# A change to a kernel

A Trainium2 kernel in raw Bass. Each change is traced through the code before it is run; then its result is given, and at the end why.

## The inputs

From the reference program:

~~~python
kernel_name = 'mk_vit_tower_d2_tok_img768_r4_ec25e6'
~~~

The reference program's inputs, by name, type and shape:

~~~text
x: float32 [16, 3, 96, 96]
L0_tok_ln1_g: float32 [768]
L0_tok_ln1_b: float32 [768]
L0_tok_W: float32 [768, 192]
L0_tok_b: float32 [192]
L0_tok_ln2_g: float32 [192]
L0_tok_ln2_b: float32 [192]
L0_tok_cls_token: float32 [192]
L0_tok_pos_embed: float32 [1, 37, 192]
L0_attn_log_slope: float32 [12]
L0_attn_Wq: float32 [192, 192]
L0_attn_Wk: float32 [192, 192]
L0_attn_Wv: float32 [192, 192]
L0_attn_Wo: float32 [192, 192]
L0_attn_Wg1: float32 [192, 16]
L0_attn_Wg2: float32 [16, 192]
L0_attn_ln_w: float32 [192]
L0_attn_ln_b: float32 [192]
L0_ffn_norm1_w: float32 [192]
L0_ffn_w_qkv: float32 [192, 1152]
L0_ffn_w_out: float32 [768, 192]
L0_ffn_norm2_w: float32 [192]
L0_ffn_w_router: float32 [192, 16]
L0_ffn_w_gate_up: float32 [16, 192, 768]
L0_ffn_w_down: float32 [16, 384, 192]
L1_attn_w_qkv: float32 [576, 192]
L1_attn_g_qkv: float32 [192]
L1_attn_w_proj: float32 [192, 192]
L1_attn_g_proj: float32 [192]
L1_ffn_gate_weight: float32 [8, 192]
L1_ffn_gate_bias: float32 [8]
L1_ffn_w1: float32 [8, 128, 192]
L1_ffn_w2: float32 [8, 192, 128]
L1_ffn_w3: float32 [8, 128, 192]
L1_ffn_sw1: float32 [128, 192]
L1_ffn_sw2: float32 [192, 128]
L1_ffn_sw3: float32 [128, 192]
~~~

## The kernel

This version passes the check below. Parts that the changes do not touch are left out, as marked.

~~~python
from contextlib import ExitStack
import numpy as np
import concourse.bass as bass
from concourse import mybir
ALU = mybir.AluOpType
ACT = mybir.ActivationFunctionType
AX = mybir.AxisListType
F32 = mybir.dt.float32
BF16 = mybir.dt.bfloat16
U32 = mybir.dt.uint32
IMAGES = 16
PATCHES = 36
SEQ = PATCHES + 1
PER_TILE = 3
ROWS = PER_TILE * SEQ
TILES = -(-IMAGES // PER_TILE)
GROUP = 3
GROUPS = TILES // GROUP
COLS = GROUP * ROWS
TOKENS = IMAGES * SEQ
E = 192
KH = E // 2
PD = 768
PCH = PD // 128
HEADS = 12
HD1 = E // HEADS
HD2 = 64
KV = 3
REP = HEADS // KV
EXPERTS0, FF0 = 16, 384
EXPERTS1, FF1 = 8, 128
MASKED = -1e30
MAGIC = 1.5 * 2.0 ** 23
RING = 4
BLOCK = 128
ASSIGNED = 2 * TOKENS
BLOCKS = (ASSIGNED + EXPERTS0 * (BLOCK - 1)) // BLOCK
OVERFLOW = BLOCKS - EXPERTS0
MORE = -(-TOKENS // BLOCK) - 1
SLOTS = BLOCKS * BLOCK
STAGES = {"first": range(EXPERTS0 + 3), "late": range(EXPERTS0 + 3, BLOCKS)}
CONST_PARTS = (("ident", 128), ("swap", 128), ("causal", ROWS), ("block", ROWS), ("ahead", ROWS),
# ... lines 43 to 46 left out
CONST_AT = {}
# ... lines 48 to 51 left out
CONST_WIDTH = _at
LN_PATCH, LN_EMBED, LN_H0, LN_DECAY, LN_H1, RMS_GQA, RMS_MOE, LN_H2, RMS_TERN, RMS_PROJ, LN_H3 = range(11)
NORMS = 11
NORM_ORDER = ([(LN_PATCH, g) for g in range(GROUPS)]
# ... lines 56 to 60 left out
EPS = {n: 1e-6 if n in (RMS_GQA, RMS_MOE) else 1e-5 for n in range(NORMS)}
def live_cols(g):
    return min(COLS, TOKENS - g * COLS)
class Semaphores(dict):
    def __init__(self, nc, ctx):
        super().__init__()
        self.nc, self.ctx = nc, ctx
    def __missing__(self, name):
        self[name] = self.ctx.enter_context(self.nc.semaphore(name))
        return self[name]
def vit_tower(nc, consts, patches, w_patch, ln1_gb, rows_e, pos_rows, cls_rows, slopes, wqk1, wv1, wo1, wg1, wg2,
              norm_cols, wqk2, wv2, wout2, wrouter0, w_gate_up, w_down, w_tern, g_tern, w_gate1, gate_bias,
              w13, w2, out):
    with ExitStack() as ctx:
        S = Semaphores(nc, ctx)
        def sb(name, shape, dt=F32):
            return ctx.enter_context(nc.sbuf_tensor(name, shape, dt))
        c_sb = sb("consts_sb", [128, CONST_WIDTH])
        xs_dram = nc.dram_tensor("xs_dram", (TOKENS, E), F32, kind="Internal").ap()
        ys_dram = nc.dram_tensor("ys_dram", (2 * TOKENS + SLOTS, E), F32, kind="Internal").ap()
# ... lines 81 to 97 left out
        UP_SLOTS, DOWN_SLOTS = 3, 4
        def const(name, rows=128):
            at, width = CONST_AT[name]
            return c_sb[0:rows, at:at + width]
# ... lines 102 to 117 left out
        def part(area, at, rows, pattern, **sizes):
            n = 1
            for size in sizes.values():
                n *= size
            return area[0:rows, at:at + n].rearrange(f"rows ({pattern}) -> rows {pattern}", **sizes)
# ... lines 123 to 143 left out
        PB = 3
        area_e = sb("area_e", [128, 2 * PB * HEADS * ROWS])
        p_buf = part(area_e, 0, ROWS, "s p n", s=PB, p=HEADS, n=ROWS)
# ... lines 147 to 155 left out
        nmax = sb("nmax", [ROWS, TILES, HEADS])
# ... lines 157 to 182 left out
        XB, YB = 4, 3
# ... lines 184 to 196 left out
        q_scale = sb("q_scale", [ROWS, TILES])
# ... lines 198 to 210 left out
        psum = [ctx.enter_context(nc.psum_tensor(f"slot{n}", [128, 2, 512], F32)) for n in range(RING)]
        def by_tile(slot, width=E, rows=ROWS):
            return slot[:].rearrange("p b (s x) -> p (b s) x", s=2)[0:rows, 0:GROUP, 0:width]
        def tile_cols(t):
            return slice(t * ROWS, (t + 1) * ROWS)
        def group_tiles(g):
            return range(g * GROUP, (g + 1) * GROUP)
        def gt(g):
            return slice(g * GROUP, (g + 1) * GROUP)
        def gcols(g, n=COLS):
            return slice(g * COLS, g * COLS + n)
        def on_tiles(ap, n=GROUP):
            return ap.unsqueeze(1).to_broadcast([ap.shape[0], n, ap.shape[1]])
        def along(ap, n):
            return ap.unsqueeze(2).to_broadcast([ap.shape[0], ap.shape[1], n])
        slot_of = {}
        ring = {"uses": 0, "freed": [[] for _ in range(RING)]}
        def take(pe, key, *freed_by):
            n = ring["uses"] % RING
            for s, value in ring["freed"][n]:
                pe.wait_ge(S[s], value)
            ring["freed"][n] = list(freed_by)
            ring["uses"] += 1
            slot_of[key] = psum[n]
            return psum[n]
        def nth(norm, g):
            return NORM_ORDER.index((norm, g)) + 1
        def late_needed(engine):
            used = engine.value_load(used_u[0:1, 0:1], min_val=0, max_val=OVERFLOW)
            return used > len(STAGES["first"]) - EXPERTS0
        block = ctx.enter_context(nc.Block())
        @block.tensor
        def _(pe):
            mm, tr = nc.tensor.matmul, nc.tensor.transpose
            def rows_to_columns(src, g, key, ready, *freed_by):
                slot = take(pe, key, *freed_by)
                for c in range(2):
                    for i, t in enumerate(group_tiles(g)):
                        last = tr(slot[0:KH, c, i * ROWS:(i + 1) * ROWS], src[:, t, c * KH:(c + 1) * KH],
                                  ident[0:ROWS, 0:ROWS])
                last.then_inc(S[ready], 1)
            def project_rows(lhs, w, g, key, ready, *freed_by):
                slot = take(pe, key, *freed_by)
                for i, t in enumerate(group_tiles(g)):
                    for c in range(2):
                        last = mm(by_tile(slot, w.shape[2])[:, i, :], lhs[:, c, tile_cols(t)], w[:, c, :],
                                  start=(c == 0), stop=(c == 1))
                last.then_inc(S[ready], 1)
# ... lines 259 to 303 left out
            def energies(t):
                for jp in range(2):
                    slot = take(pe, ("energy", t, jp), ("energy_decayed", 2 * t + jp + 1))
                    for m in range(3):
                        for b in range(2):
                            r = 32 * (2 * jp + b)
                            last = mm(slot[0:ROWS, b, m * ROWS:(m + 1) * ROWS], qk1[r:r + 32, 1, m, tile_cols(t)],
                                      qk1[r:r + 32, 0, m, tile_cols(t)], start=True, stop=True)
                    last.then_inc(S["energy_done"], 1)
            def decay_values(t):
                slot = take(pe, ("decay_out", t), ("o1_gated", t + 1))
                pe.wait_ge(S["energy_decayed"], 2 * t + 2)
                for m in range(3):
                    for j in range(4):
                        at = t * E + (4 * m + j) * HD1
                        last = mm(slot[32 * j:32 * j + 32, 0, m * ROWS:(m + 1) * ROWS], v1_wide[:, at:at + 32],
                                  p_buf[:, t % PB, j * 3 + m, :], start=True, stop=True)
                last.then_inc(S["decay_out_done"], 1)
            pe.wait_ge(S["v1_silu"], GROUPS)
            pe.wait_ge(S["v1_edge"], 1)
            def project_out1(g):
                pe.wait_ge(S["o1_gated"], 3 * g + 3)
                slot = take(pe, ("attn1", g), ("attn1_normed", g + 1))
                for i, t in enumerate(group_tiles(g)):
                    for m in range(3):
                        last = mm(by_tile(slot)[:, i, :], o1_c[:, m, tile_cols(t)], wo1_sb[:, m, :],
                                  start=(m == 0), stop=(m == 2))
                last.then_inc(S["attn1_done"], 1)
# ... lines 332 to 340 left out
            def project_qk2(g, u):
                n = 4 * g + u
                slot = take(pe, ("qk2", g, u), ("qk2_raw", n + 1))
                for b in range(2):
                    for c in range(2):
                        last = mm(slot[:, b, 0:COLS], wqk2_sb[:, c, 2 * u + b, :], x_t[:, c, gcols(g)],
                                  start=(c == 0), stop=(c == 1))
                last.then_inc(S["qk2_done"], 1)
            def swap_qk2(g, u):
                n = 4 * g + u
                pe.wait_ge(S["qk2_raw"], n + 1)
                slot = take(pe, ("swap", g, u), ("qk2_sin", n + 1))
                for b in range(2):
                    last = mm(slot[:, b, 0:COLS], const("swap"), raw[:, n % 2, b, :], start=True, stop=True)
                last.then_inc(S["qk2_swapped"], 1)
# ... lines 356 to 368 left out
            def masked_scores2(t):
                for u, heads in enumerate((REP, 2)):
                    slot = take(pe, ("score2", t, u), ("probs", 2 * t + u + 1))
                    for b in range(2):
                        mm(slot[0:ROWS, b, 0:heads * ROWS], ident_bf[0:ROWS, 0:ROWS],
                           on_tiles(causal_bf[:], heads), start=True, stop=False, skip_group_check=True)
                    for i in range(heads):
                        for b in range(2):
                            q, k = (i, 6) if u == 0 else (4 + i, 7)
                            r = 64 * b
                            last = mm(slot[0:ROWS, b, i * ROWS:(i + 1) * ROWS], qk2[r:r + 64, q, tile_cols(t)],
                                      qk2[r:r + 64, k, tile_cols(t)], start=False, stop=True, skip_group_check=True)
                    last.then_inc(S["score_done"], 1)
            def turn_probs(base, t):
                for u, heads in enumerate((8, 4)):
                    n = base + t
                    slot = take(pe, ("probs_t", n, u), ("probs_t_dve" if u == 0 else "probs_t_act", n + 1))
                    if base == 0:
                        pe.wait_ge(S["probs_scaled"], 2 * n + u + 1)
                    else:
                        pe.wait_ge(S["probs"], 2 * n + 2)
                    for i in range(heads):
                        last = tr(slot[0:ROWS, i // 4, (i % 4) * ROWS:(i % 4 + 1) * ROWS],
                                  p_buf[:, (TILES + n) % PB, 8 * u + i, :], ident[0:ROWS, 0:ROWS])
                    last.then_inc(S["probs_turned"], 1)
            def attend2(t):
                pe.wait_ge(S["probs_t_dve"], t + 1)
                pe.wait_ge(S["probs_t_act"], t + 1)
                slot = take(pe, ("attend2", t), ("o2_t_ready", t + 1))
                for b, at, heads, kvs in ((0, 0, 4, (0, 1)), (1, 8, 2, (2, 2))):
                    for half, kv in enumerate(kvs):
                        first = at + half * heads
                        last = mm(slot[64 * half:64 * half + 64, b, 0:heads * ROWS], v2[:, t, kv, :],
                                  pt_buf[:, t % PB, first:first + heads, :], start=True, stop=True)
                last.then_inc(S["attended"], 1)
            def project_out2(g):
                pe.wait_ge(S["o2_t_ready"], 3 * g + 3)
                slot = take(pe, ("attn2", g), ("hh_ready", g + 1))
                for i, t in enumerate(group_tiles(g)):
                    for c in range(6):
                        last = mm(by_tile(slot)[:, i, :], o2_t[:, c, tile_cols(t)], wout2_sb[:, c, :],
                                  start=(c == 0), stop=(c == 5))
                last.then_inc(S["attn2_done"], 1)
# ... lines 412 to 429 left out
            def feed_up(n, w, columns):
                for part in range(2):
                    slot = take(pe, ("ff", n, part), ("ff_silu" if part == 0 else "ff_hidden", n + 1))
                    for c in range(2):
                        for g in range(GROUPS):
                            last = mm(slot[:, g, 0:live_cols(g)], w(c, part), columns[:, c, gcols(g, live_cols(g))],
                                      start=(c == 0), stop=(c == 1))
                    last.then_inc(S["ff_up"], 1)
            def feed_down(n, down, pieces, hidden_after):
                for g in range(GROUPS):
                    slot = take(pe, ("down", n, g), ("ff_added", GROUPS * n + g + 1))
                    pe.wait_ge(S["ff_hidden"], hidden_after)
                    for i, t in enumerate(group_tiles(g)):
                        rows = min(ROWS, TOKENS - t * ROWS)
                        for c in range(pieces):
                            last = mm(by_tile(slot, rows=rows)[:, i, :], hid[:, n % 2, c, t * ROWS:t * ROWS + rows],
                                      down[:, c, :], start=(c == 0), stop=(c == pieces - 1))
                    last.then_inc(S["ff_down"], 1)
# ... lines 448 to 469 left out
                def turn_block(n):
                    pe.wait_ge(S[f"{when}_in{n % XB}"], 16 * (n // XB + 1))
                    slot = take(pe, (when, "turned", n), (f"{when}_columns", n + 1))
                    for c in range(2):
                        last = tr(slot[0:KH, 0, c * BLOCK:(c + 1) * BLOCK], xb[:, n % XB, c * KH:(c + 1) * KH], ident)
                    last.then_inc(S[f"{when}_turned"], 1)
                def block_up(n):
                    pe.wait_ge(S[f"{when}_columns"], n + 1)
                    pe.wait_ge(S[f"{when}_up_loaded{n % UP_SLOTS}"], 16 * (n // UP_SLOTS + 1))
                    slot = take(pe, (when, "up", n), (f"{when}_hidden", n + 1))
                    for gate_or_up in range(2):
                        for m in range(FF0 // 128):
                            at = gate_or_up * FF0 + m * 128
                            for c in range(2):
                                last = mm(slot[:, gate_or_up, m * BLOCK:(m + 1) * BLOCK],
                                          wgu_sb[:, n % UP_SLOTS, c, at:at + 128], xb_t[:, n % 2, c, :],
                                          start=(c == 0), stop=(c == 1))
                        last.then_inc(S[f"{when}_up"], 1)
                def block_down(n):
                    pe.wait_ge(S[f"{when}_hidden"], n + 1)
                    pe.wait_ge(S[f"{when}_down_loaded{n % DOWN_SLOTS}"], 16 * (n // DOWN_SLOTS + 1))
                    slot = take(pe, (when, "down", n), (f"{when}_out", n + 1))
                    for c in range(3):
                        last = mm(slot[:, 0, 0:E], hid_t[:, n % 2, c, :], wdn_sb[:, n % DOWN_SLOTS, c, :],
                                  start=(c == 0), stop=(c == 2))
                    last.then_inc(S[f"{when}_down"], 1)
# ... lines 496 to 502 left out
                        block_down(n - 1)
                pe.wait_ge(S[f"{when}_out"], len(blocks))
                ring["freed"] = [[] for _ in range(RING)]
            pe.wait_ge(S["slots_ready"], 1)
            late = late_needed(pe)
            run_blocks("first")
            with pe.If(late):
                run_blocks("late")
            def turn_ints(g, n):
                pe.wait_ge(S["quantised"], n + 1)
                slot = take(pe, ("ints_t", n), ("ints_t_ready", n + 1))
                view = slot[:].bitcast(BF16)
                for c in range(2):
                    for i, t in enumerate(group_tiles(g)):
                        last = tr(view[0:KH, c, i * 112:i * 112 + ROWS], q_int[:, t, c * KH:(c + 1) * KH],
                                  ident_bf[0:ROWS, 0:ROWS])
                last.then_inc(S["ints_turned"], 1)
            def project_ints(g):
                turn_ints(g, g)
                slot = take(pe, ("dq", g), ("dq_ready", g + 1))
                for i, t in enumerate(group_tiles(g)):
                    pe.wait_ge(S["diag_ready"], t + 1)
                    last = mm(slot[:, 0, i * ROWS:(i + 1) * ROWS], ones[0:ROWS, :], diag[:, t % 2, :],
                              start=True, stop=True)
                    last.then_inc(S["dq_done"], 1)
                pe.wait_ge(S["tern_ready"], 1)
                pe.wait_ge(S["ints_t_ready"], g + 1)
                for m in range(3):
                    slot = take(pe, ("qk3", g, m), ("k3_scaled", 3 * g + m + 1), ("q3_copied", 3 * g + m + 1))
                    for b in range(2):
                        for c in range(2):
                            at = b * 384 + m * 128
                            last = mm(slot[:, b, 0:COLS], tern[:, c, at:at + 128], q_int_t[:, c, gcols(g)],
                                      start=(c == 0), stop=(c == 1))
                    last.then_inc(S["qk3_done"], 1)
                project_rows(q_int_t, tern[:, :, 768:960], g, ("v3", g), "v3_done", ("v3_scaled", g + 1))
            def masked_scores3(t):
                n = TILES + t
                for jp in range(2):
                    slot = take(pe, ("score3", t, jp), ("below_max", 2 * t + jp + 1))
                    for b in range(2):
                        mm(slot[0:ROWS, b, 0:COLS], ident_bf[0:ROWS, 0:ROWS], on_tiles(block_bf[:], 3),
                           start=True, stop=False, skip_group_check=True)
                    for m in range(3):
                        for b in range(2):
                            r = 32 * (2 * jp + b)
                            last = mm(slot[0:ROWS, b, m * ROWS:(m + 1) * ROWS], qk3[r:r + 32, 0, m, tile_cols(t)],
                                      qk3[r:r + 32, 1, m, tile_cols(t)], start=False, stop=True, skip_group_check=True)
                    last.then_inc(S["score_done"], 1)
            def attend3(t):
                n = TILES + t
                pe.wait_ge(S["probs_t_dve"], n + 1)
                pe.wait_ge(S["probs_t_act"], n + 1)
                slot = take(pe, ("attend3", t), ("o3_columns", t + 1))
                for m in range(3):
                    for j in range(4):
                        p = 3 * j + m
                        at = (t * HEADS + 4 * m + j) * (HD1 + 1)
                        last = mm(slot[32 * j:32 * j + 32, 0, m * ROWS:(m + 1) * ROWS], v3_wide[:, at:at + 32],
                                  pt_buf[:, n % PB, p, :], start=True, stop=True)
                last.then_inc(S["attended"], 1)
            def turn_back3(t):
                pe.wait_ge(S["o3_columns"], t + 1)
                slot = take(pe, ("o3_rows", t), ("o3_scaled", t + 1))
                for m in range(3):
                    last = tr(slot[0:ROWS, 0, m * 128:(m + 1) * 128], o3_c[:, t % 2, m * ROWS:(m + 1) * ROWS], ident)
                last.then_inc(S["o3_turned"], 1)
            project_ints(0)
            for t in range(TILES):
                if t == 1:
                    project_ints(1)
                pe.wait_ge(S["k3_scaled"], 3 * (t // GROUP) + 3)
                pe.wait_ge(S["q3_copied"], 3 * (t // GROUP) + 3)
                pe.wait_ge(S["v3_scaled"], t // GROUP + 1)
                masked_scores3(t)
                if t >= 1:
                    turn_probs(TILES, t - 1)
                if t >= 2:
                    attend3(t - 2)
                if t >= 3:
                    turn_back3(t - 3)
            def project_out3(g):
                pe.wait_ge(S["ints_t_ready"], 2 + g + 1)
                project_rows(q_int_t, tern[:, :, 960:1152], g, ("attn3", g), "attn3_done", ("h3_ready", g + 1))
# ... lines 587 to 598 left out
            def w13(n):
                return lambda c, part: w13_sb[:, c, order[n], part * FF1:(part + 1) * FF1]
            shared = []
            for g in range(GROUPS):
                pe.wait_ge(S["x_normed"], 6 + g + 1)
                rows_to_columns(xn, g, ("x4_t", g), "x_turned", ("x_t_ready", 4 + g + 1))
                if not shared:
                    shared = [take(pe, ("ff", 0, part), ("ff_silu" if part == 0 else "ff_hidden", 1)) for part in range(2)]
                pe.wait_ge(S["x_t_ready"], 4 + g + 1)
                for part in range(2):
# ... lines 609 to 620 left out
        def _(sp):
            def load(dst, src, sem):
                sp.dma_start(dst, src).then_inc(S[sem], 16)
# ... lines 624 to 646 left out
            def expert_of(b):
                return b if b < EXPERTS0 else overflow_expert[b - EXPERTS0]
            def load_up(when, n):
                if n < len(STAGES[when]):
                    if n >= UP_SLOTS:
                        sp.wait_ge(S[f"{when}_up"], 2 * (n - UP_SLOTS + 1))
                    load(wgu_sb[:, n % UP_SLOTS], w_gate_up[expert_of(STAGES[when][n])].rearrange("(c p) n -> p c n", p=KH),
                         f"{when}_up_loaded{n % UP_SLOTS}")
            def load_down(when, n):
                if n < len(STAGES[when]):
                    if n >= DOWN_SLOTS:
                        sp.wait_ge(S[f"{when}_down"], n - DOWN_SLOTS + 1)
                    load(wdn_sb[:, n % DOWN_SLOTS], w_down[expert_of(STAGES[when][n])].rearrange("(c p) n -> p c n", p=128),
                         f"{when}_down_loaded{n % DOWN_SLOTS}")
            def first_weights(when):
                for n in range(UP_SLOTS):
                    load_up(when, n)
                    load_down(when, n)
            def stream_blocks(when):
                for n in range(len(STAGES[when])):
                    load_up(when, n + UP_SLOTS)
                    load_down(when, n + UP_SLOTS)
# ... lines 669 to 705 left out
            def power(norm, g):
                pool.wait_ge(S["norm_var"], nth(norm, g))
                nc.gpsimd.tensor_tensor(rstd[:, norm, gt(g)], ve[:, norm, gt(g)], half_neg[:, gt(g)],
                                        ALU.pow).then_inc(S["norm_rstd"], 1)
# ... lines 710 to 729 left out
            nc.gpsimd.tensor_copy(before_bf[:], const("before"))
# ... lines 731 to 762 left out
                def gather(n):
                    if n < len(blocks):
                        if n >= XB:
                            pool.wait_ge(S[f"{when}_turned"], n - XB + 1)
                        nc.gpsimd.indirect_dma_start(
                            xb[:, n % XB, :], None, xs_dram,
                            bass.IndirectOffsetOnAxis(ap=source_u[:, blocks[n]:blocks[n] + 1], axis=0)).then_inc(
                                S[f"{when}_in{n % XB}"], 16)
# ... lines 771 to 790 left out
        def _(act):
            fn = nc.scalar.activation
            act.wait_ge(S["ln1_loaded"], 16)
            for g in range(GROUPS):
                for u in range(PCH // 2):
                    act.wait_ge(S["patch_turned"], 3 * g + u + 1)
                    for b in ((1,) if g == 0 else (0, 1)):
                        c = 2 * u + b
                        fn(patch_t[:, c, gcols(g)], slot_of[("patch_t", g, u)][:, b, 0:COLS], ACT.Identity,
                           scale=ln1_sb[:, 0, c:c + 1], bias=ln1_sb[:, 1, c:c + 1]).then_inc(S["patch_t_act"], 1)
            act.wait_ge(S["consts_loaded"], 16)
            act.wait_ge(S["slopes_loaded"], 16)
            for hd in range(HEADS):
                last = fn(decay[:, hd % 4, hd // 4, :], const("ahead", ROWS), ACT.Exp, scale=slope_sb[:, hd:hd + 1])
            last.then_inc(S["decay_exp"], 1)
            def columns(key, turned, n, g, dst, ready):
                act.wait_ge(S[turned], n)
                fn(dst[:, :, gcols(g)], slot_of[key][0:KH, :, 0:COLS], ACT.Copy).then_inc(S[ready], 1)
            for g in range(GROUPS):
                columns(("x0_t", g), "x_turned", g + 1, g, x_t, "x_t_ready")
                for m in range(3):
                    act.wait_ge(S["qk1_done"], 3 * g + m + 1)
                    fn(qk1[:, :, m, gcols(g)], slot_of[("qk1", g, m)][:, :, 0:COLS], ACT.Silu).then_inc(S["qk1_silu"], 1)
                act.wait_ge(S["v1_done"], g + 1)
                fn(v1[:, gt(g), :], by_tile(slot_of[("v1", g)]), ACT.Silu).then_inc(S["v1_silu"], 1)
                act.wait_ge(S["g1_done"], g + 1)
                fn(g1_t[:, gcols(g)], slot_of[("g1", g)][0:KH, 0, 0:COLS], ACT.Copy).then_inc(S["g1_copied"], 1)
                for u, parts in enumerate((slice(0, 2), slice(2, 3))):
                    act.wait_ge(S["gate1_done"], 2 * g + u + 1)
                    fn(gate1[:, parts, gcols(g)], slot_of[("gate1", g, u)][:, 0:2 - u, 0:COLS], ACT.Tanh,
                       scale=0.5).then_inc(S["gate1_tanh"], 1)
            act.wait_ge(S["norm_cols_loaded"], 16)
            for g in range(GROUPS):
                act.wait_ge(S["x_turned"], 2 + g + 1)
                for c in range(2):
                    last = fn(x_t[:, c, gcols(g)], slot_of[("x1_t", g)][0:KH, c, 0:COLS], ACT.Copy,
                              scale=ncol_sb[:, c, 0:1])
                last.then_inc(S["x_t_ready"], 1)
                for u in range(4):
                    n = 4 * g + u
                    act.wait_ge(S["qk2_done"], n + 1)
                    if n >= 2:
                        act.wait_ge(S["qk2_swapped"], n - 1)
                        act.wait_ge(S["qk2_cos"], n - 1)
                    fn(raw[:, n % 2], slot_of[("qk2", g, u)][:, :, 0:COLS], ACT.Copy).then_inc(S["qk2_raw"], 1)
                act.wait_ge(S["v2_done"], g + 1)
                src = by_tile(slot_of[("v2", g)])
                for i, t in enumerate(group_tiles(g)):
                    last = fn(v2[:, t, :, :], src[:, i, :].rearrange("p (k d) -> p k d", k=KV), ACT.Copy)
                last.then_inc(S["v2_copied"], 1)
            def exps(n, unit, heads, src):
                act.wait_ge(S["nmax_ready"], 2 * n + unit + 1)
                if n >= PB:
                    act.wait_ge(S["probs_turned"], 2 * (n - PB + 1))
                for i in range(heads):
                    at = 8 * unit + i
                    last = fn(p_buf[:, (TILES + n) % PB, at, :], src(i), ACT.Exp, bias=nmax[:, n, at:at + 1],
                              accum_out=rsum[:, n, at:at + 1])
                last.then_inc(S["probs"], 1)
            def turned_probs(n):
                act.wait_ge(S["probs_turned"], 2 * n + 2)
                if n >= PB:
                    act.wait_ge(S["attended"], n - PB + 1)
                fn(pt_buf[:, n % PB, 8:12, :], slot_of[("probs_t", n, 1)][0:ROWS, 0, 0:4 * ROWS].rearrange(
                    "p (i x) -> p i x", x=ROWS), ACT.Copy).then_inc(S["probs_t_act"], 1)
            def columns2(t):
                act.wait_ge(S["attended"], t + 1)
                for b, c in enumerate((slice(0, 4), slice(4, 6))):
                    heads = 4 - 2 * b
                    last = fn(o2_t[:, c, tile_cols(t)], slot_of[("attend2", t)][:, b, 0:heads * ROWS].rearrange(
                        "p (i n) -> p i n", n=ROWS), ACT.Copy)
                last.then_inc(S["o2_t_ready"], 1)
# ... lines 863 to 873 left out
            for g in range(GROUPS):
                act.wait_ge(S["x_turned"], 4 + g + 1)
                for c in range(2):
                    last = fn(m_t[:, c, gcols(g)], slot_of[("m_t", g)][0:KH, c, 0:COLS], ACT.Copy,
                              scale=ncol_sb[:, c, 1:2])
                last.then_inc(S["m_t_ready"], 1)
            act.wait_ge(S["top0_ready"], 1)
            fn(pair_w[:, 1, :], rt[0][:, :, 0], ACT.Exp).then_inc(S["router_exp"], 1)
            def run_blocks(when):
                blocks = STAGES[when]
                def block_columns(n):
                    act.wait_ge(S[f"{when}_turned"], n + 1)
                    if n >= 2:
                        act.wait_ge(S[f"{when}_up"], 2 * (n - 1))
                    for c in range(2):
                        last = fn(xb_t[:, n % 2, c, :], slot_of[(when, "turned", n)][0:KH, 0, c * BLOCK:(c + 1) * BLOCK],
                                  ACT.Copy, scale=ncol_sb[:, c, 1:2])
                    last.then_inc(S[f"{when}_columns"], 1)
                block_columns(0)
                for n in range(len(blocks)):
                    if n + 1 < len(blocks):
                        block_columns(n + 1)
                    act.wait_ge(S[f"{when}_up"], 2 * n + 1)
                    if n >= 2:
                        act.wait_ge(S[f"{when}_hidden"], n - 1)
                    fn(sb_silu[:, n % 2, :], slot_of[(when, "up", n)][:, 0, 0:3 * BLOCK],
                       ACT.Silu).then_inc(S[f"{when}_silu"], 1)
            act.wait_ge(S["slots_ready"], 1)
            late = late_needed(act)
            run_blocks("first")
            with act.If(late):
                run_blocks("late")
            def silu(n):
                act.wait_ge(S["ff_up"], 2 * n + 1)
                if n >= 2:
                    act.wait_ge(S["ff_hidden"], n - 1)
                for g in range(GROUPS):
                    last = fn(silu_buf[:, n % 2, gcols(g, live_cols(g))], slot_of[("ff", n, 0)][:, g, 0:live_cols(g)],
                              ACT.Silu)
                last.then_inc(S["ff_silu"], 1)
            def int_columns(n, g):
                act.wait_ge(S["ints_turned"], n + 1)
                view = slot_of[("ints_t", n)][:].bitcast(BF16)
                for c in range(2):
                    last = fn(q_int_t[:, c, gcols(g)].rearrange("p (i x) -> p i x", x=ROWS),
                              view[0:KH, c, 0:3 * 112].rearrange("p (i x) -> p i x", x=112)[:, :, 0:ROWS], ACT.Copy)
                last.then_inc(S["ints_t_ready"], 1)
            def scales_and_queries(g):
                int_columns(g, g)
                act.wait_ge(S["dq_done"], 3 * g + 3)
                fn(dq[:, gcols(g)], slot_of[("dq", g)][:, 0, 0:COLS], ACT.Copy).then_inc(S["dq_ready"], 1)
                for m in range(3):
                    act.wait_ge(S["qk3_done"], 3 * g + m + 1)
                    fn(qk3[:, 0, m, gcols(g)], slot_of[("qk3", g, m)][:, 0, 0:COLS], ACT.Copy).then_inc(S["q3_copied"], 1)
            def columns3(t):
                act.wait_ge(S["attended"], TILES + t + 1)
                if t >= 2:
                    act.wait_ge(S["o3_turned"], t - 1)
                fn(o3_c[:, t % 2, :], slot_of[("attend3", t)][:, 0, 0:COLS], ACT.Copy).then_inc(S["o3_columns"], 1)
            for g in range(GROUPS):
                scales_and_queries(g)
            for t in range(TILES):
                n = TILES + t
                for jp in range(2):
                    act.wait_ge(S["below_max"], 2 * t + jp + 1)
                    p = p_buf[:, (TILES + n) % PB, 6 * jp:6 * jp + 6, :]
                    fn(p, p, ACT.Exp, scale=q_scale[:, t:t + 1]).then_inc(S["probs"], 1)
                if t >= 1:
                    turned_probs(TILES + t - 1)
                if t >= 2:
                    columns3(t - 2)
            turned_probs(2 * TILES - 1)
            columns3(TILES - 2)
            columns3(TILES - 1)
            for g in range(GROUPS):
                int_columns(2 + g, g)
            for g in range(GROUPS):
                columns(("x4_t", g), "x_turned", 6 + g + 1, g, x_t, "x_t_ready")
            silu(0)
            for g in range(GROUPS):
                act.wait_ge(S["logits1_done"], g + 1)
                fn(lg[:, gt(g), 0:EXPERTS1], by_tile(slot_of[("logits1", g)], EXPERTS1),
                   ACT.Sigmoid).then_inc(S["logits1_sigmoid"], 1)
            for n in range(1, EXPERTS1 + 1):
                silu(n)
        @block.vector
        def _(dve):
            v = nc.vector
            link = {"n": 0}
            def after(ins):
                link["n"] += 1
                ins.then_inc(S["dve_step"], 1)
                dve.wait_ge(S["dve_step"], link["n"])
            def statistics(norm, g, src, square=False, pieces=1, rms=None, plain=True, begun=0):
                width = src.shape[2] // pieces
                for i, t in enumerate(group_tiles(g)):
                    if i < begun:
                        continue
                    for p in range(pieces):
                        last = v.bn_stats(stats[:, t, p, :], src[:, i, p * width:(p + 1) * width])
                after(last)
                for t in group_tiles(g):
                    last = v.bn_aggr(mv[:, norm, t, :], stats[:, t, 0:pieces, :].rearrange("p a b -> p (a b)"))
                after(last)
                if square:
                    after(v.tensor_tensor(vt[:, norm, gt(g)], mv[:, norm, gt(g), 0], mv[:, norm, gt(g), 0], ALU.mult))
# ... lines 980 to 987 left out
            def normalise(norm, g, dst, src, centre=True, rms=None):
                scale = norm if rms is None else rms
                dve.wait_ge(S["norm_rstd"], nth(scale, g))
                for i, t in enumerate(group_tiles(g)):
                    r = rstd[:, scale, t:t + 1]
                    if centre:
                        last = v.tensor_scalar(dst[:, i, :], src[:, i, :], mv[:, norm, t, 0:1], r, ALU.subtract, ALU.mult)
                    else:
                        last = v.tensor_scalar(dst[:, i, :], src[:, i, :], r, None, ALU.mult)
                return last
# ... lines 998 to 1032 left out
            def gated(t):
                dve.wait_ge(S["decay_out_done"], t + 1)
                dve.wait_ge(S["gate1_tanh"], 2 * (t // GROUP) + 2)
                v.scalar_tensor_tensor(o1_c[:, :, tile_cols(t)], gate1[:, :, tile_cols(t)], 1.0,
                                       slot_of[("decay_out", t)][:, 0, 0:COLS].rearrange("p (m n) -> p m n", m=3),
                                       ALU.add, ALU.mult).then_inc(S["o1_gated"], 1)
            def decayed(t):
                for jp in range(2):
                    dve.wait_ge(S["energy_done"], 2 * t + jp + 1)
                    if t >= PB:
                        dve.wait_ge(S["decay_out_done"], t - PB + 1)
                    v.tensor_tensor(p_buf[:, t % PB, 6 * jp:6 * jp + 6, :].rearrange("p (b m) n -> p b (m n)", b=2),
                                    slot_of[("energy", t, jp)][0:ROWS, :, 0:COLS],
                                    decay[:, 2 * jp:2 * jp + 2].rearrange("p b m n -> p b (m n)"),
                                    ALU.mult).then_inc(S["energy_decayed"], 1)
            def decay_norm_statistics(g):
                dve.wait_ge(S["attn1_done"], g + 1)
                statistics(LN_DECAY, g, by_tile(slot_of[("attn1", g)]))
            def h1_and_statistics(g):
                last = normalise(LN_DECAY, g, z0[:, gt(g), :], by_tile(slot_of[("attn1", g)]))
                last.then_inc(S["attn1_normed"], 1)
                dve.wait_ge(S["attn1_normed"], g + 1)
                after(v.tensor_tensor(z0[:, gt(g), :], z0[:, gt(g), :], on_tiles(re_sb[:, 3, :]), ALU.mult))
                dve.wait_ge(S["h0_shifted"], g + 1)
                v.tensor_tensor(h[1][:, gt(g), :], h[1][:, gt(g), :], z0[:, gt(g), :], ALU.add).then_inc(S["h1_ready"], 1)
                dve.wait_ge(S["h1_ready"], g + 1)
                statistics(LN_H1, g, h[1][:, gt(g), :], rms=RMS_GQA)
            def gqa_rows(g):
                normalise(LN_H1, g, xn[:, gt(g), :], h[1][:, gt(g), :], rms=RMS_GQA).then_inc(S["x_normed"], 1)
            def x2_rows(g):
                normalise(LN_H1, g, x2[:, gt(g), :], h[1][:, gt(g), :]).then_inc(S["x2_ready"], 1)
# ... lines 1064 to 1099 left out
            def negative_max(n, unit, src, per):
                dve.wait_ge(S["score_done"], 2 * n + unit + 1)
                at = (8 if n < TILES else 6) * unit
                dst = nmax[:, n % TILES, at:at + 2 * per].rearrange("p (b i) -> p b i", b=2)
                return v.tensor_reduce(dst, src, AX.X, ALU.max, negate=True)
            def turned_probs(n):
                dve.wait_ge(S["probs_turned"], 2 * n + 1)
                if n >= PB:
                    dve.wait_ge(S["attended"], n - PB + 1)
                v.tensor_copy(pt_buf[:, n % PB, 0:8, :].rearrange("p (b i) x -> p b (i x)", b=2),
                              slot_of[("probs_t", n, 0)][0:ROWS, :, 0:4 * ROWS]).then_inc(S["probs_t_dve"], 1)
            def scaled_probs(t, u):
                dve.wait_ge(S["probs"], 2 * t + u + 1)
                heads = slice(8 * u, 8 + 4 * u)
                after(v.reciprocal(rsum[:, t, heads], rsum[:, t, heads]))
                p = p_buf[:, t % PB, heads, :]
                v.tensor_tensor(p, p, along(rsum[:, t:t + 1, heads].rearrange("p t h -> p (t h)"), ROWS),
                                ALU.mult).then_inc(S["probs_scaled"], 1)
# ... lines 1118 to 1182 left out
            def spread(ap, n):
                return ap.unsqueeze(2).to_broadcast([ROWS, 2 * TILES, n])
# ... lines 1185 to 1247 left out
            def hidden(n, buffer, piece):
                dve.wait_ge(S["ff_silu"], n + 1)
                dve.wait_ge(S["ff_up"], 2 * n + 2)
                for g in range(GROUPS):
                    cols = gcols(g, live_cols(g))
                    last = v.tensor_tensor(hid[:, buffer, piece, cols], silu_buf[:, n % 2, cols],
                                           slot_of[("ff", n, 1)][:, g, 0:live_cols(g)], ALU.mult)
                last.then_inc(S["ff_hidden"], 1)
            def add_expert(n, dst, weight):
                for g in range(GROUPS):
                    dve.wait_ge(S["ff_down"], GROUPS * n + g + 1)
                    for i, t in enumerate(group_tiles(g)):
                        rows = min(ROWS, TOKENS - t * ROWS)
                        last = v.scalar_tensor_tensor(dst[0:rows, t, :], by_tile(slot_of[("down", n, g)], rows=rows)[:, i, :],
                                                      weight(t, rows), dst[0:rows, t, :], ALU.mult, ALU.add)
                    last.then_inc(S["ff_added"], 1)
            def gained(g, norm, src, gain, centre):
                for i, t in enumerate(group_tiles(g)):
                    if centre:
                        last = v.scalar_tensor_tensor(qa[:, t, :], src[:, i, :], mv[:, norm, t, 0:1], gt_sb[:, gain, :],
                                                      ALU.subtract, ALU.mult)
                    else:
                        last = v.tensor_tensor(qa[:, t, :], src[:, i, :], gt_sb[:, gain, :], ALU.mult)
                after(last)
                return v.tensor_reduce(amax[:, gt(g), 0:1], qa[:, gt(g), :], AX.X, ALU.max, apply_absolute_value=True)
            def quantise(g, n, scale):
                k = n // 2
                after(v.tensor_tensor(amax[:, gt(g), 0], amax[:, gt(g), 0], scale, ALU.mult))
                after(v.tensor_scalar(amax[:, gt(g), 1:2], amax[:, gt(g), 0:1], 1e-5, 1.0 / 127.0, ALU.max, ALU.mult))
                after(v.reciprocal(amax[:, gt(g), 2:3], amax[:, gt(g), 1:2]))
                v.tensor_scalar(amax[:, gt(g), 3:4], amax[:, gt(g), 1:2], tern_mean[0:ROWS, k:k + 1], None, ALU.mult)
                after(v.tensor_tensor(amax[:, gt(g), 2], amax[:, gt(g), 2], scale, ALU.mult))
                for t in group_tiles(g):
                    last = v.tensor_scalar(qb[:, t, :], qa[:, t, :], amax[:, t, 2:3], 127.0, ALU.mult, ALU.min)
                after(last)
                after(v.tensor_scalar(qb[:, gt(g), :], qb[:, gt(g), :], -128.0, MAGIC, ALU.max, ALU.add))
                v.tensor_scalar(q_int[:, gt(g), :], qb[:, gt(g), :], MAGIC, None, ALU.subtract).then_inc(S["quantised"], 1)
            def h2_rows(g):
                dve.wait_ge(S[f"tokens_back{g}"], 32 if g == 0 else 64)
                for k in range(2):
                    for t in group_tiles(g):
                        rows = min(ROWS, TOKENS - t * ROWS)
                        last = v.scalar_tensor_tensor(h[2][0:rows, t, :], yg[0:rows, k, t, :], pair_w[0:rows, k, t:t + 1],
                                                      h[2][0:rows, t, :], ALU.mult, ALU.add)
                    after(last)
                statistics(LN_H2, g, h[2][:, gt(g), :], rms=RMS_TERN, plain=False)
                after(gained(g, LN_H2, h[2][:, gt(g), :], 0, centre=True))
            def quantised_rows(g):
                dve.wait_ge(S["norm_rstd"], nth(RMS_TERN, g))
                quantise(g, g, rstd[:, RMS_TERN, gt(g)])
                v.tensor_scalar(q_scale[:, gt(g)], amax[:, gt(g), 3], HD1 ** -0.5, None, ALU.mult)
                for t in group_tiles(g):
                    if t >= 2:
                        dve.wait_ge(S["dq_done"], t - 1)
                    v.tensor_scalar(diag[:, t % 2, :], ident[0:ROWS, 0:ROWS], amax[:, t, 3:4], None,
                                    ALU.mult).then_inc(S["diag_ready"], 1)
            def keys_and_values3(g):
                dve.wait_ge(S["dq_ready"], g + 1)
                for m in range(3):
                    dve.wait_ge(S["qk3_done"], 3 * g + m + 1)
                    v.tensor_tensor(qk3[:, 1, m, gcols(g)], slot_of[("qk3", g, m)][:, 1, 0:COLS], dq[:, gcols(g)],
                                    ALU.mult).then_inc(S["k3_scaled"], 1)
                dve.wait_ge(S["v3_done"], g + 1)
                src = by_tile(slot_of[("v3", g)])
                for i, t in enumerate(group_tiles(g)):
                    last = v.tensor_scalar(v3[:, t, :, 0:HD1], src[:, i, :].rearrange("p (k d) -> p k d", k=HEADS),
                                           amax[:, t, 3:4], None, ALU.mult)
                last.then_inc(S["v3_scaled"], 1)
            def below_max3(t):
                n = TILES + t
                if n >= PB:
                    dve.wait_ge(S["probs_turned"], 2 * (n - PB + 1))
                for jp in range(2):
                    src = slot_of[("score3", t, jp)][0:ROWS, :, 0:COLS].rearrange("p b (i x) -> p b i x", x=ROWS)
                    after(negative_max(n, jp, src, 3))
                    heads = slice(6 * jp, 6 * jp + 6)
                    v.tensor_tensor(p_buf[:, (TILES + n) % PB, heads, :].rearrange("p (b i) x -> p b i x", b=2), src,
                                    nmax[:, t, heads].rearrange("p (b i) -> p b i", b=2).unsqueeze(3).to_broadcast(
                                        [ROWS, 2, 3, ROWS]), ALU.add).then_inc(S["below_max"], 1)
            def scaled3(t):
                dve.wait_ge(S["o3_turned"], t + 1)
                src = slot_of[("o3_rows", t)][0:ROWS, 0, 0:384].rearrange("p (i d) -> p i d", d=32)
                after(v.reciprocal(rsum[:, t, :], src[:, :, HD1]))
                v.tensor_tensor(o3[:, t, :].rearrange("p (i d) -> p i d", d=HD1), src[:, :, 0:HD1],
                                along(rsum[:, t, :], HD1), ALU.mult).then_inc(S["o3_scaled"], 1)
            h2_rows(0)
            quantised_rows(0)
            v.memset(v3[:, :, :, HD1:HD1 + 1], 1.0)
            v.memset(v3_wide[:, TILES * HEADS * (HD1 + 1):], 0.0)
            h2_rows(1)
            keys_and_values3(0)
            quantised_rows(1)
            below_max3(0)
            keys_and_values3(1)
            for t in range(TILES):
                if t >= 1:
                    below_max3(t)
                if t >= 1:
                    turned_probs(TILES + t - 1)
                if t >= 3:
                    scaled3(t - 3)
            turned_probs(2 * TILES - 1)
            dve.wait_ge(S["o3_scaled"], 3)
            statistics(RMS_PROJ, 0, o3[:, gt(0), :], square=True)
            def quantised_projection(g):
                dve.wait_ge(S["norm_rstd"], nth(RMS_PROJ, g))
                quantise(g, 2 + g, rstd[:, RMS_PROJ, gt(g)])
            def h3_rows(g):
                dve.wait_ge(S["attn3_done"], g + 1)
                src = by_tile(slot_of[("attn3", g)])
                for i, t in enumerate(group_tiles(g)):
                    last = v.scalar_tensor_tensor(h[3][:, t, :], src[:, i, :], amax[:, t, 3:4], h[2][:, t, :],
                                                  ALU.mult, ALU.add)
                last.then_inc(S["h3_ready"], 1)
                dve.wait_ge(S["h3_ready"], g + 1)
                statistics(LN_H3, g, h[3][:, gt(g), :])
# ... lines 1364 to 1384 left out
            def two_largest(values, width, hot):
                for t in range(TILES):
                    last = v.max(top[:, t, :], values[:, t, 0:8])
                after(last)
                for t in range(TILES):
                    last = v.max_index(top_i[:, t, :], top[:, t, :], values[:, t, 0:8])
                after(last)
                after(v.tensor_copy(top_f[:], top_i[:, :, 0:2]))
                numbers = on_tiles(const("iota", ROWS)[:, 0:width], TILES)
                v.tensor_tensor(hot, numbers, along(top_f[:, :, 0], width), ALU.is_equal)
                after(v.tensor_tensor(rt[3][:, :, 0:width], numbers, along(top_f[:, :, 1], width), ALU.is_equal))
                after(v.tensor_tensor(hot, hot, rt[3][:, :, 0:width], ALU.add))
# ... lines 1397 to 1409 left out
            for n in range(1, EXPERTS1 + 2):
                if n <= EXPERTS1:
                    hidden(n, n % 2, 0)
                if n == 1:
                    add_expert(0, h[3], lambda t, rows: 1.0)
                else:
                    dve.wait_ge(S["ff_added"], GROUPS * (n - 1))
                    add_expert(n - 1, h[3], lambda t, rows: comb1[0:rows, t, n - 2:n - 1])
def constants():
    c = np.zeros((128, CONST_WIDTH), np.float32)
    def put(name, value):
        at, width = CONST_AT[name]
        c[:value.shape[0], at:at + width] = value.reshape(value.shape[0], width)
# ... lines 1423 to 1455 left out
_OUT = (IMAGES, SEQ, E)
def kernel(**inputs):
# ... lines 1458 to 1463 left out
    def channels_first(w):
        return w.reshape(16, 16, 3, -1).transpose(2, 0, 1, 3).reshape(PD, -1)
# ... lines 1466 to 1469 left out
    def padded_heads(w):
        p = np.zeros((w.shape[0], HEADS, 32), np.float32)
        p[:, :, :HD1] = w.reshape(w.shape[0], HEADS, HD1)
        return p.reshape(w.shape[0], 3, 128)
# ... lines 1474 to 1510 left out
    for name, value in arrays.items():
        arrays[name] = value = np.ascontiguousarray(value)
        args.append(nc.dram_tensor(name, value.shape, mybir.dt.from_np(value.dtype), kind="ExternalInput").ap())
    out = nc.dram_tensor("out", (TOKENS, E), F32, kind="ExternalOutput").ap()
# ... lines 1515 to 1518 left out
~~~

## The check

Each version is built for the chip and then run in the instruction-level simulator with its race detector on. The run must end, and the outputs must be finite and agree with the reference within bounds. A version can fail by a data race, a semaphore race, a deadlock, NaN or inf, wrong values, a read of memory that it has not written, or a refusal by the build. The simulator fills memory that was never written with NaN and refuses most reads of bytes that still belong to an earlier tile.

## Change 1, to the kernel above

~~~diff
--- before.py
+++ after.py
@@ -539,7 +539,7 @@
             def masked_scores3(t):
                 n = TILES + t
                 for jp in range(2):
-                    slot = take(pe, ("score3", t, jp), ("below_max", 2 * t + jp + 1))
+                    slot = take(pe, ("score3", t, jp), ("below_max", 2 * t + 1) if jp == 0 else ("probs", 2 * n + 2))
                     for b in range(2):
                         mm(slot[0:ROWS, b, 0:COLS], ident_bf[0:ROWS, 0:ROWS], on_tiles(block_bf[:], 3),
                            start=True, stop=False, skip_group_check=True)
@@ -934,10 +934,15 @@
                 scales_and_queries(g)
             for t in range(TILES):
                 n = TILES + t
-                for jp in range(2):
-                    act.wait_ge(S["below_max"], 2 * t + jp + 1)
-                    p = p_buf[:, (TILES + n) % PB, 6 * jp:6 * jp + 6, :]
-                    fn(p, p, ACT.Exp, scale=q_scale[:, t:t + 1]).then_inc(S["probs"], 1)
+                act.wait_ge(S["below_max"], 2 * t + 1)
+                p = p_buf[:, (TILES + n) % PB, 0:6, :]
+                fn(p, p, ACT.Exp, scale=q_scale[:, t:t + 1]).then_inc(S["probs"], 1)
+                act.wait_ge(S["below_max"], 2 * t + 2)
+                for i in range(6):
+                    last = fn(p_buf[:, (TILES + n) % PB, 6 + i, :],
+                              slot_of[("score3", t, 1)][0:ROWS, i // 3, (i % 3) * ROWS:(i % 3 + 1) * ROWS], ACT.Exp,
+                              bias=nmax[:, t, 6 + i:7 + i], scale=q_scale[:, t:t + 1])
+                last.then_inc(S["probs"], 1)
                 if t >= 1:
                     turned_probs(TILES + t - 1)
                 if t >= 2:
@@ -1321,6 +1326,10 @@
                     src = slot_of[("score3", t, jp)][0:ROWS, :, 0:COLS].rearrange("p b (i x) -> p b i x", x=ROWS)
                     after(negative_max(n, jp, src, 3))
                     heads = slice(6 * jp, 6 * jp + 6)
+                    if jp == 1:
+                        v.tensor_scalar(nmax[:, t, heads], nmax[:, t, heads], q_scale[:, t:t + 1], None,
+                                        ALU.mult).then_inc(S["below_max"], 1)
+                        continue
                     v.tensor_tensor(p_buf[:, (TILES + n) % PB, heads, :].rearrange("p (b i) x -> p b i x", b=2), src,
                                     nmax[:, t, heads].rearrange("p (b i) -> p b i", b=2).unsqueeze(3).to_broadcast(
                                         [ROWS, 2, 3, ROWS]), ALU.add).then_inc(S["below_max"], 1)
~~~

### Trace

1. The diff, hunk by hunk.
 - PE `masked_scores3`: the slot of ("score3", t, 0) is still freed by `below_max` 2t+1. The slot of ("score3", t, 1) is now freed by `probs` 2n+2, with n = TILES + t.
 - ACT t loop: the jp=0 exp over p_buf heads 0..5 is kept. The jp=1 exp becomes six activations from PSUM slot ("score3", t, 1) into p_buf heads 6..11, with bias `nmax[:, t, 6+i]` and scale `q_scale`. One `probs` increment comes after the sixth.
 - DVE `below_max3`: for jp=1 the add into p_buf is replaced by an in-place `nmax *= q_scale` that increments `below_max`.

2. Constants: IMAGES 16 and PER_TILE 3 give TILES = 6; GROUP 3, GROUPS 2, RING 4, PB 3, ROWS 111, COLS 333.

3. Does the arithmetic still match? Before: exp(q_scale·(s + nmax)). Now: exp(q_scale·s + q_scale·nmax). The Trainium skill's ScalarE page gives func(scale·in + bias) as one fused multiply-add, so the two agree apart from rounding. Masked entries near -1e30 times a small positive scale still give exp = 0. The values hold.

4. Indices. `negative_max(n, 1, src, 3)` with n >= TILES sets `at = 6`, writing `nmax[:, t, 6:12]` in the order (b, i). ACT reads head 6+i from bank i//3, columns (i%3)·111 onward, which is the same (b, i) order. For i=5 that is bank 1, columns 222..333. Shapes are [111,111] to [111,111], with [111,1] pointers. The operands are legal for ACT reading PSUM and writing SBUF.

5. Is `q_scale` written before the new DVE read? `quantised_rows(g)` writes it with no increment. `after(negative_max(...))` then waits for a later DVE instruction to complete; the DVE queue is strict FIFO, so the write is over. The same wait covers the in-place read of `nmax`. ACT's bias read sits behind `act.wait_ge(S["below_max"], 2 * t + 2)`, which the scaling instruction posts.

6. Who protects p_buf heads 6..11 from being overwritten while PE still turns the older tile? DVE waits `probs_turned` 2·(n - PB + 1) at the head of `below_max3`, and ACT comes after DVE through `below_max`. For t=0, n=6: probs_turned 8 means tile 3 has been turned; slot (6+6)%3 = 0 equals (6+3)%3 = 0. Closed through that chain.

7. PSUM conflict: DVE's max over slot ("score3", t, 1) has completed before the scaling instruction, hence before ACT reads. No two engines read that slot together.

8. Semaphore values. `probs` before this phase: `exps` posts one per unit, two units for six tiles, so 12; `turn_probs` waiting 2n+2 for n=6, that is 14 after tile 0, agrees. The freed value for t=0 is 2·6+2 = 14, met only by ACT's jp=1 exp of t=0.

9. Who waits for that 14, and when? PE's order is printed: `project_ints(0)`, then t=0 makes `masked_scores3(0)` only, since turn_probs, attend3 and turn_back3 need t >= 1, 2, 3. Then at t=1 `project_ints(1)` comes first. Number the ring uses from score3(0,0) as k:
 - k: score3(0,0), freed by below_max 1
 - k+1: score3(0,1), freed by probs 14
 - k+2: ints_t 1
 - k+3: dq 1
 - k+4: qk3(1,0), same slot as k, waits below_max 1
 - k+5: qk3(1,1), same slot as k+1, waits probs 14.
 The `take` runs `pe.wait_ge(S[s], value)` before the matmuls of qk3(1,1), so `qk3_done` stands at 3 + 1 = 4 while PE waits there.

10. Can ACT give probs 14 at that point? ACT's printed order is `for g in range(GROUPS): scales_and_queries(g)`, and only afterwards `for t in range(TILES)`. `scales_and_queries(1)` does `int_columns(1, 1)`, waits `dq_done` 6, and then for m = 0, 1, 2 waits `qk3_done` 4, 5, 6. With m=0 it passes at 4 and posts `q3_copied`. With m=1 it needs 5, which the last matmul of qk3(1,1) posts.

11. So PE waits in take of qk3(1,1) for probs 14; ACT, which alone raises probs from 12, waits for qk3_done 5 from that same group. Could another engine raise either? `qk3_done` is incremented in `project_ints` by PE; the printed `probs` increments are all ACT's. DVE runs below_max3(0), then stops in `keys_and_values3(1)` at its own `qk3_done` 5. Nothing breaks the cycle.

12. The old value shows the contrast: below_max 2 came from DVE's `below_max3(0)`, called before `keys_and_values3(1)`, and needed nothing from ACT's later t loop. The new free condition moved the release to an engine that had not yet entered that loop.

13. Does anything fail earlier? Up to that point PE has run score3(0,*), ints_t 1, dq 1 and qk3(1,0); DVE has run the scaling of nmax for t=0, covered in step 5. The new ACT reads never start. Later releases, for example score3(t,1) for t >= 1, would have ACT already in its loop, so they add nothing before this stop.

14. Weighing: arithmetic, operands and data ordering all close. The ring wait at qk3(1,1) forms a PE–ACT cycle fixed by program order and ring position, independent of timing. The forecast is a deadlock in the first pass over t=1.

Verdict before the run: it deadlocks (chance of passing: 2 in 100).

### Result

The version deadlocked.

~~~text
DeadlockException: Deadlock detected!
simulate(): machine quiescent with 54 timeline(s) still parked — deadlock:
  core 0 I-1600: parked on SemWait { wait: SyncWait { sync_type: semaphore, id: 137, ant_name: Some("probs"), wait_mode: sem_ge_imm, wait_value: Some(14), wait_reg: None }, receive_overhead_ns: 29 }
  core 0 I-2496: parked on SemWait { wait: SyncWait { sync_type: semaphore, id: 217, ant_name: Some("ff_added"), wait_mode: sem_ge_imm, wait_value: Some(17), wait_reg: None }, receive_overhead_ns: 0 }
  core 0 I-2804: parked on SemWait { wait: SyncWait { sync_type: semaphore, id: 237, ant_name: Some("norm_var"), wait_mode: sem_ge_imm, wait_value:
~~~

## Trying a fix

Steps 9 to 11 found this. I-1600, parked on `probs` 14, is likely PE's take for qk3(1,1); the other waits shown are downstream, and the message is cut. ACT must run tile 0's exps before `scales_and_queries(1)`; this keeps the new release.

~~~diff
--- before.py
+++ after.py
@@ -931,7 +931,8 @@
                     act.wait_ge(S["o3_turned"], t - 1)
                 fn(o3_c[:, t % 2, :], slot_of[("attend3", t)][:, 0, 0:COLS], ACT.Copy).then_inc(S["o3_columns"], 1)
-            for g in range(GROUPS):
-                scales_and_queries(g)
+            scales_and_queries(0)
             for t in range(TILES):
+                if t == 1:
+                    scales_and_queries(1)
                 n = TILES + t
                 act.wait_ge(S["below_max"], 2 * t + 1)
~~~

Tile 0's exps need `below_max` 2. DVE reaches it after `quantised_rows(1)`, whose `dq_done` 4 comes from PE before PE waits for `ints_t_ready` 2. ACT then posts `probs` 14 and serves group 1. Later releases, `probs` 16 to 24, precede no wait that ACT needs first. The risk is a fault in the six PSUM exps that never ran, or in a left-out alias; both look unlikely. Chance of passing: 90 in 100.

The patched version passed the check.

The run confirms that `probs` 14 can now be posted and that the six PSUM exps hold in the simulator; nothing was run on a chip. The patch cures the fault and keeps the whole change. It gives up ACT starting group 1's columns before `below_max` 2. "ACT must run" is too strong: just before ACT's wait for `qk3_done` 5 would also serve. "Downstream" is only likely.

## Why change 1 failed

The deciding rule, that a release must not depend on work behind its own wait, comes from the code. Before the change the slot was released by DVE's `below_max3(0)`, ahead of `keys_and_values3(1)`, so it needed nothing that ACT does after `scales_and_queries(0)`. A chip would hang too: the Trainium skill's debugging page lists unsatisfiable semaphore waits as a cause.

The trace in hindsight. Steps 9 to 11 decided it, and they hold. Step 8's 12 rests on the calls of `exps`, which stand in left-out lines; the printed `turn_probs` wait of 2n + 2 fits it.

The result settles step 13's doubt that something might fail earlier. The patched version keeps the new activations and the in-place `nmax` scaling, so in the simulator steps 3 to 7 hold.

To carry over. When a ring slot's release moves to another engine's semaphore, count forward to the next user of that slot and check that the releasing engine can post the value before it waits, directly or through another engine, on anything that the engine taking the slot issues at or after that use.
